# AdaLN-conditioned attention, feed-forward and gated mixture-of-experts transformer block

A Trainium2 kernel in raw Bass, and a series of changes to it. Each change is traced through the code, then its result is given.

The kernel gives each engine its own instruction stream, and every order between engines is a counted semaphore. The sync engine streams weights and token groups into SBUF. The pool engine (and once the vector engine) splits the attention, feed-forward and expert weights into a high part and a remainder, and the tensor engine forms the products with these weights from three matmuls each. Attention runs over 8 head groups and 4 token groups of 512 tokens, then the feed-forward part, then the experts as 28 chunks of 128 hidden rows in 7 weight groups. In the expert part the scalar and vector engines turn the `GATE`, `UP` and `COMB` banks into hidden values, `down` accumulates four chunks per unit in the two `DOWN` banks, and `add_down` adds each unit into `acc`. At the end the tensor engine transposes `acc` by token group, and the vector engine adds the input before the store.

## The inputs

The reference program's inputs, by name, type and shape:

~~~text
x: float32 [16, 128, 256]
cond_2048: float32 [16, 256]
L0_cond_ada_w: float32 [256, 1536]
L0_cond_ada_b: float32 [1536]
L0_cond_qkv_w: float32 [256, 6144]
L0_cond_qkv_b: float32 [6144]
L0_cond_out_w: float32 [2048, 256]
L0_cond_out_b: float32 [256]
L0_cond_ffn_w1: float32 [256, 1024]
L0_cond_ffn_b1: float32 [1024]
L0_cond_ffn_w2: float32 [1024, 256]
L0_cond_ffn_b2: float32 [256]
L0_ffn_router_w: float32 [16, 256]
L0_ffn_w_gate: float32 [16, 256, 176]
L0_ffn_w_up: float32 [16, 256, 176]
L0_ffn_w_down: float32 [16, 176, 256]
L0_ffn_sh_gate: float32 [256, 704]
L0_ffn_sh_up: float32 [256, 704]
L0_ffn_sh_down: float32 [704, 256]
L0_ffn_sh_gate_w: float32 [256, 1]
~~~

## The kernel

This version passes the check below. Parts that the changes do not touch are left out, as marked.

~~~python
import concourse.bass as bass
from concourse import mybir
from contextlib import ExitStack
B, T, D = 16, 128, 256
H, DH = 16, 128
MLP = 1024
E, TOPK, I_MOE, I_SH = 16, 4, 176, 704
P = 128
KD = D // P
N = 512
TG = B * T // N
BG = N // T
HG = 2
NHG = H // HG
UNITS = NHG * TG
BODY = 2 * TG
SCALE = DH ** -0.5
LN_EPS = 1e-6
F1 = MLP // P
HID = E * I_MOE + I_SH
CH = -(-HID // P)
CG = 4
NCG = CH // CG
EG = E + 1
SELK = 32 + EG
LAG = 2
def adaln_moe_kernel(nc, x, condT, ada_w, bias, bqk, bv, wqkv, wo, w1, w2, router, wgu, wd, sel, ident, out):
    f32 = mybir.dt.float32
    f32r = mybir.dt.float32r
    ALU = mybir.AluOpType
    ACT = mybir.ActivationFunctionType
    AX = mybir.AxisListType
    ADA_B, OUT_B, B1, B2 = 0, 12, 14, 22
    SHIFT1, SCALE1, GATE1, SHIFT2, SCALE2, GATE2 = 0, 2, 4, 6, 8, 10
    x_tok_view = x.rearrange("(g b t) d -> g t b d", b=BG, t=T)
    out_view = out.rearrange("(g b t) d -> g t b d", b=BG, t=T)
    with ExitStack() as ctx:
        def sb(name, shape, dt=f32):
            return ctx.enter_context(nc.sbuf_tensor(name, shape, dt))
        def sem(name):
            return ctx.enter_context(nc.semaphore(name))
# ... lines 42 to 69 left out
        mhalf = sb("mhalf", [P, BG])
        ones = sb("ones", [P, 1])
        rmax = sb("rmax", [P, 2, BG])
        negm = sb("negm", [P, 2, BG])
        rsum = sb("rsum", [P, 2, BG])
        rinv = sb("rinv", [P, 2, BG])
        ada_w_sb = acc[:, :, 0:1536]
        x_in = work[:, 0:2048].rearrange("p (r b d) -> p r b d", r=2, b=BG)
        xhat1 = work[:, 2048:4096].rearrange("p (r b d) -> p r b d", r=2, b=BG)
        mod1 = work[:, 4096:6144].rearrange("p (r k n) -> p r k n", r=2, k=KD)
# ... lines 80 to 97 left out
        def rt(i, n):
            return work[:, 4096 + 512 * i:4096 + 512 * i + B * n].rearrange("p (b e) -> p b e", b=B)
        logits = sb("logits", [P, B, EG])
        shifted, expd, pr, top, rest, comb = rt(0, E), rt(1, EG), rt(2, E), rt(3, 8), rt(4, E), rt(5, EG)
# ... lines 102 to 107 left out
        bank = [ctx.enter_context(nc.psum_tensor(f"bank{i}", [P, N], f32)) for i in range(8)]
        PROJ, SC, PT, OB, OP = bank[0:2], bank[2:4], bank[4], bank[5], bank[6:8]
        GATE, UP, COMB, DOWN = bank[0:2], bank[2:4], bank[4:6], bank[6:8]
        s_load = sem("s_load")
        s_x = [sem("s_x0"), sem("s_x1")]
        s_raw = [sem("s_raw0"), sem("s_raw1")]
        s_w1raw, s_w2raw = sem("s_w1raw"), sem("s_w2raw")
        s_graw = sem("s_graw")
        s_pool = sem("s_pool")
        s_act = sem("s_act")
        s_v = sem("s_v")
# ... lines 119 to 121 left out
        s_rstd = sem("s_rstd")
        s_xhat = sem("s_xhat")
        s_xT = sem("s_xT")
        s_mod = sem("s_mod")
# ... lines 126 to 142 left out
        s_acc = sem("s_acc")
        s_clr = sem("s_clr")
        s_w12 = sem("s_w12")
        s_xt2 = sem("s_xt2")
# ... lines 147 to 160 left out
        s_comb = sem("s_comb")
        s_cT = sem("s_cT")
        s_ch = sem("s_ch")
        s_cl = sem("s_cl")
        s_wgu = sem("s_wgu")
        s_wdn = sem("s_wdn")
        s_wg = sem("s_wg")
        s_t1 = sem("s_t1")
        s_hl = sem("s_hl")
        s_czero = sem("s_czero")
        s_gu = sem("s_gu")
        s_g = sem("s_g")
        s_sil = sem("s_sil")
        s_hw = sem("s_hw")
        s_hh3 = sem("s_hh3")
        s_hl3 = sem("s_hl3")
        s_d = sem("s_d")
        s_da = sem("s_da")
        s_xf = [sem("s_xf0"), sem("s_xf1")]
        s_fT = sem("s_fT")
        s_fin = sem("s_fin")
        s_out = [sem("s_out0"), sem("s_out1")]
        PARTS = ((0, 0), (0, 1), (1, 0))
        block = ctx.enter_context(nc.Block())
        def flat(ap):
            dims = " ".join("abcd"[:len(ap.shape) - 1])
            return ap.rearrange(f"p {dims} -> p ({dims})")
        def split(eng, halves, whole, done, own, high=None):
            high = s_pool if high is None else high
            hi, lo, whole = flat(halves[:, 0]), flat(halves[:, 1]), flat(whole)
            eng.tensor_tensor(hi, whole, ones[:, 0:1].to_broadcast(whole.shape), ALU.mult).then_inc(high, 1)
            eng.wait_ge(high, own)
            eng.tensor_tensor(lo, whole, hi.bitcast(f32), ALU.subtract).then_inc(done, 1)
        @block.sync
        def _(sp):
            sp.dma_start(cond_sb[:, :, :], condT).then_inc(s_load, 16)
            sp.dma_start(ada_w_sb, ada_w).then_inc(s_load, 16)
            sp.dma_start(bias_sb[:, :], bias).then_inc(s_load, 16)
            sp.dma_start(id_sb[:, :], ident).then_inc(s_load, 16)
            sp.dma_start(router_sb[:, :, :], router).then_inc(s_load, 16)
            def load_heads(hg, r):
                sp.dma_start(raw_qkv[r], wqkv[hg]).then_inc(s_raw[r], 16)
                sp.dma_start(raw_o[r], wo[hg]).then_inc(s_raw[r], 16)
                sp.dma_start(bqk_sb[:, r], bqk[hg]).then_inc(s_raw[r], 16)
                sp.dma_start(bv_sb[:, r], bv[hg].to_broadcast([P, HG * DH])).then_inc(s_raw[r], 16)
            def load_group(g):
                sp.dma_start(raw_gu, wgu[g]).then_inc(s_graw, 16)
                sp.dma_start(raw_d, wd[g]).then_inc(s_graw, 16)
                sp.dma_start(raw_sel, sel[g]).then_inc(s_graw, 16)
            load_heads(0, 0)
            for g in range(TG):
                if g >= 2:
                    sp.wait_ge(s_xhat, g - 1)
                sp.dma_start(x_in[:, g % 2], x_tok_view[g]).then_inc(s_x[g % 2], 16)
            load_heads(1, 1)
            with sp.Fori(1, NHG // 2) as it:
                for r in range(2):
                    sp.wait_ge(s_wo, 2 * it + (r - 1))
                    sp.wait_ge(s_vv, 16 * it + (8 * r - 8))
                    load_heads(2 * it + r, r)
            sp.wait_ge(s_wo, NHG)
            sp.dma_start(raw_w1, w1).then_inc(s_w1raw, 16)
            sp.dma_start(raw_w2, w2).then_inc(s_w2raw, 16)
            sp.wait_ge(s_w12, 2)
            load_group(0)
            sp.wait_ge(s_op, 2 * UNITS)
            for g in range(TG):
                if g >= 1:
                    sp.wait_ge(s_xt2, g)
                sp.dma_start(x_tok2, x_tok_view[g]).then_inc(s_x2in, 16)
            with sp.Fori(1, NCG) as g:
                sp.wait_ge(s_wg, g)
                load_group(g)
            sp.wait_ge(s_ch, 1)
            for g in range(TG):
                if g >= 2:
                    sp.wait_ge(s_fin, g - 1)
                sp.dma_start(x_fin[:, g % 2], x_tok_view[g]).then_inc(s_xf[g % 2], 16)
                if g >= 1:
                    sp.wait_ge(s_fin, g)
                    sp.dma_start(out_view[g - 1], y_fin[:, (g - 1) % 2]).then_inc(s_out[(g - 1) % 2], 16)
            sp.wait_ge(s_fin, TG)
            sp.dma_start(out_view[TG - 1], y_fin[:, (TG - 1) % 2]).then_inc(s_out[(TG - 1) % 2], 16)
            sp.wait_ge(s_out[0], 16 * TG // 2)
            sp.wait_ge(s_out[1], 16 * TG // 2)
        def split_group(eng, r, own, done=None):
            split(eng, wgu_hl[r], raw_gu.rearrange("p (k c g n) -> p k c g n", k=KD, c=CG, g=2), s_wgu, own, done)
            split(eng, wd_hl[r], raw_d.rearrange("p (c n) -> p c n", c=CG), s_wdn, own + 1, done)
            eng.tensor_copy(sel_r[r], raw_sel.rearrange("p (c n) -> p c n", c=CG)).then_inc(s_wg, 1)
        @block.gpsimd
        def _(pool):
            pool.memset(mhalf[:, :], -0.5).then_inc(s_pool, 1)
            pool.memset(ones[:, :], 1.0).then_inc(s_pool, 1)
            own = 2
            def inverse_root(g, r, own):
                pool.wait_ge(s_var, g + 1)
                pool.tensor_scalar(veps[:, r], mv[:, r, :, 1], LN_EPS, None, ALU.add).then_inc(s_pool, 1)
                pool.wait_ge(s_pool, own + 1)
                pool.tensor_tensor(rstd[:, r], veps[:, r], mhalf[:, :], ALU.pow).then_inc(s_rstd, 1)
                return own + 1
            for g in range(TG):
                if g >= 2:
                    pool.wait_ge(s_xhat, g - 1)
                own = inverse_root(g, g % 2, own)
                if g == 0:
                    pool.wait_ge(s_raw[0], 64)
                    split(pool, wqkv_hl[:, 0], raw_qkv[0], s_wq, own + 1)
                    own += 1
            split(pool, wo_hl[:, 0], raw_o[0], s_wo, own + 1)
            pool.wait_ge(s_ada_mm, 1)
            pool.memset(acc[:, :, :], 0.0).then_inc(s_clr, 1)
            pool.wait_ge(s_raw[1], 64)
            split(pool, wqkv_hl[:, 1], raw_qkv[1], s_wq, own + 2)
            split(pool, wo_hl[:, 1], raw_o[1], s_wo, own + 3)
            own += 3
            with pool.Fori(1, NHG // 2) as it:
                for r in range(2):
                    pool.wait_ge(s_raw[r], 64 * it + 64)
                    pool.wait_ge(s_pj, 48 * it + (24 * r - 24))
                    split(pool, wqkv_hl[:, r], raw_qkv[r], s_wq, 4 * it + (own - 4 + 2 * r + 1))
                    pool.wait_ge(s_op, 16 * it + (8 * r - 8))
                    split(pool, wo_hl[:, r], raw_o[r], s_wo, 4 * it + (own - 4 + 2 * r + 2))
            own += 4 * (NHG // 2 - 1)
            pool.wait_ge(s_w1raw, 16)
            split(pool, w1_hl, raw_w1, s_w12, own + 1)
            pool.wait_ge(s_w2raw, 16)
            split(pool, w2_hl, raw_w2, s_w12, own + 2)
            own += 2
            for g in range(TG):
                own = inverse_root(TG + g, 0, own)
            pool.wait_ge(s_t1, KD * TG)
            pool.memset(acc[:, :, :], 0.0).then_inc(s_clr, 1)
            pool.wait_ge(s_graw, 96)
            pool.wait_ge(s_f2, TG)
            split_group(pool, 1, own + 1)
            own += 2
            with pool.Fori(1, NCG // 2) as it:
                for r in range(2):
                    pool.wait_ge(s_graw, 96 * it + (48 * r + 48))
                    pool.wait_ge(s_d, 8 * it + (4 * r - 4))
                    split_group(pool, r, 4 * it + (own - 4 + 2 * r + 1))
            own += 4 * (NCG // 2 - 1)
            pool.wait_ge(s_graw, 48 * NCG)
            pool.wait_ge(s_d, TG * (NCG - 2))
            split_group(pool, 0, own + 1)
        def n_of(it, j, per, c):
            return per * BODY * it + (per * j + c)
        @block.scalar
        def _(act):
# ... lines 310 to 314 left out
            def project(it, j, tile):
                act.wait_ge(s_pj, n_of(it, j, 6, tile + 1))
                dst = (qT if tile < HG else kT)[:, j % 2, tile % HG]
                r = (j % BODY) // TG
                nc.scalar.activation(dst, PROJ[tile % 2][:, :], ACT.Identity,
                                     bias=bqk_sb[:, r, tile:tile + 1]).then_inc(s_qk, 1)
# ... lines 321 to 372 left out
            def chunk(k0, i):
                act.wait_ge(s_g, k0 + (i + 1))
                nc.scalar.activation(sil[:, i % 2], GATE[i % 2][:, :], ACT.Silu).then_inc(s_sil, 1)
                act.wait_ge(s_hw, k0 + (i + 1))
                nc.scalar.activation(hid_hl[:, i % 4, 0], hw[:, i % 2], ACT.Copy).then_inc(s_hh3, 1)
            act.wait_ge(s_czero, 1)
            for g in range(TG):
                act.wait_ge(s_cT, g + 1)
                nc.scalar.activation(comb_r[0:EG, N * g:N * g + N], bank[4 + g % 2][0:EG, :], ACT.Copy)\
                    .then_inc(s_ch, 1)
            with act.Fori(0, NCG // 2) as it:
                for i in range(2 * TG * CG):
                    chunk(2 * TG * CG * it, i)
            for i in range(TG * CG):
                chunk(2 * TG * CG * (NCG // 2), i)
        @block.vector
        def _(dve):
# ... lines 390 to 392 left out
            nc.vector.tensor_tensor(ada_sb[:, :, :], bank[0][:, 0:12 * B].rearrange("p (c b) -> p c b", b=B),
                                    bias_sb[:, ADA_B:ADA_B + 12].unsqueeze(2).to_broadcast([P, 12, B]),
                                    ALU.add).then_inc(s_v, 1)
            dve.wait_ge(s_v, 1)
# ... lines 397 to 401 left out
            def ada_of(c, g):
                return ada_sb[:, c, BG * g:BG * g + BG].unsqueeze(2).to_broadcast([P, BG, T])
            def by_batch(ap):
                return ap.rearrange("p (b t) -> p b t", b=BG)
            def statistics(source, r, own):
                for b in range(BG):
                    nc.vector.bn_stats(out=stats[:, b], in_=source(b)).then_inc(s_v, 1)
                dve.wait_ge(s_v, own + BG)
                for b in range(BG):
                    last = nc.vector.bn_aggr(out=mv[:, r, b], in_=stats[:, b])
                last.then_inc(s_var, 1)
                return own + BG
            def normalise(g, source, target, r):
                dve.wait_ge(s_rstd, g + 1)
                for b in range(BG):
                    last = nc.vector.tensor_scalar(target[:, b], source(b), mv[:, r, b, 0:1], rstd[:, r, b:b + 1],
                                                   ALU.subtract, ALU.mult)
                last.then_inc(s_xhat, 1)
            def modulate(g, turned, target, scale, shift, own):
                for c in range(KD):
                    nc.vector.tensor_tensor(by_batch(target[:, c]), by_batch(turned[c][:, :]), ada_of(scale + c, g),
                                            ALU.mult).then_inc(s_v, 1)
                    dve.wait_ge(s_v, own + 1)
                    nc.vector.tensor_tensor(by_batch(target[:, c]), by_batch(target[:, c]), ada_of(shift + c, g),
                                            ALU.add).then_inc(s_mod, 1)
                    own += 1
                return own
            def low_half(target, whole, high):
                return nc.vector.tensor_tensor(target, whole, high.bitcast(f32), ALU.subtract)
            def first_part(g, own):
                dve.wait_ge(s_x[g % 2], 16 * (g // 2 + 1))
                own = statistics(lambda b: x_in[:, g % 2, b], g % 2, own)
                normalise(g, lambda b: x_in[:, g % 2, b], xhat1[:, g % 2], g % 2)
                return own
            def second_part(g, own):
                dve.wait_ge(s_xT, g + 1)
                own = modulate(g, bank[2 + 2 * (g % 2):4 + 2 * (g % 2)], mod1[:, g % 2], SCALE1, SHIFT1, own)
                for c in range(KD):
                    dve.wait_ge(s_x1h, KD * g + c + 1)
                    low_half(tok_hl[:, 1, c, N * g:N * g + N], mod1[:, g % 2, c], tok_hl[:, 0, c, N * g:N * g + N])\
                        .then_inc(s_x1l, 1)
                return own
# ... lines 444 to 448 left out
            def head(it, j, base):
                for m in range(2):
                    dve.wait_ge(s_s, n_of(it, j, 2, m + 1))
                    nc.vector.tensor_reduce(rmax[:, m], SC[m][:, :].rearrange("p (i n) -> p i n", i=4), AX.X, ALU.max)\
                        .then_inc(s_v, 1)
                    dve.wait_ge(s_v, n_of(it, j, 4, base + m + 1))
                    nc.vector.tensor_scalar(negm[:, m], rmax[:, m], -SCALE, None, ALU.mult).then_inc(s_negm, 1)
                normal(it, j, base, 0)
            def normal(it, j, base, m):
                dve.wait_ge(s_exp, n_of(it, j, 2, m + 1))
                nc.vector.reciprocal(rinv[:, m], rsum[:, m]).then_inc(s_v, 1)
                dve.wait_ge(s_v, n_of(it, j, 4, base + 3 + m))
                nc.vector.tensor_tensor(probs[:, m], probs[:, m], rinv[:, m].unsqueeze(2).to_broadcast([P, 4, T]),
                                        ALU.mult).then_inc(s_pn, 1)
            def add_projection(it, j):
                g = j % TG
                for m in range(KD):
                    dve.wait_ge(s_op, n_of(it, j, 2, m + 1))
                    here = acc[:, m, N * g:N * g + N]
                    nc.vector.tensor_tensor(here, OP[m][:, :], here, ALU.add).then_inc(s_acc, 1)
            def project_v(it, j, tile):
                dve.wait_ge(s_pj, n_of(it, j, 6, 4 + tile + 1))
                r = (j % BODY) // TG
                nc.vector.tensor_tensor(v_sb[:, j % 2, 2 * tile:2 * tile + 2],
                                        PROJ[tile][:, :].rearrange("p (b n) -> p b n", b=2),
                                        bv_sb[:, r].unsqueeze(1).to_broadcast([P, 2, HG * DH]), ALU.add)\
                    .then_inc(s_vv, 1)
            def tail(it, j, base, more):
                normal(it, j, base, 1)
                for m in range(2):
                    dve.wait_ge(s_oh, n_of(it, j, 2, m + 1))
                    low_half(o_hl[:, 1, :, 256 * m:256 * m + 256], OB[:, :].rearrange("p (h n) -> p h n", h=HG),
                             o_hl[:, 0, :, 256 * m:256 * m + 256]).then_inc(s_ol, 1)
                    if more:
                        project_v(it, j + 1, m)
            dve.wait_ge(s_raw[0], 64)
            for tile in range(2):
                project_v(0, 0, tile)
            dve.wait_ge(s_clr, 1)
            base = own
            head(0, 0, base)
# ... lines 490 to 508 left out
            for g in range(TG):
                cols = slice(N * g, N * g + N)
                for c in range(KD):
                    nc.vector.scalar_tensor_tensor(out=by_batch(yT[:, c]), in0=by_batch(acc[:, c, cols]),
                                                   scalar=bias_sb[:, OUT_B + c:OUT_B + c + 1], in1=ada_of(GATE1 + c, g),
                                                   op0=ALU.add, op1=ALU.mult).then_inc(s_t1, 1)
                    dve.wait_ge(s_t1, KD * g + c + 1)
                    dve.wait_ge(s_xt2, g + 1)
                    nc.vector.tensor_tensor(yT[:, c], bank[2 + c][:, :], yT[:, c], ALU.add).then_inc(s_y, 1)
                dve.wait_ge(s_yt, g + 1)
                def source(b):
                    return bank[4 + b // 2][:, D * (b % 2):D * (b % 2) + D]
                own = statistics(source, 0, own)
                normalise(TG + g, source, xhat2, 0)
# ... lines 523 to 527 left out
                for c in range(F1):
                    dve.wait_ge(s_fh, F1 * g + c + 1)
                    low_half(hid_hl[:, c % 4, 1], gel[:, c % 2], hid_hl[:, c % 4, 0]).then_inc(s_fl, 1)
                    if g == 0 and c == 0:
                        dve.wait_ge(s_graw, 48)
                        split_group(nc.vector, 0, own + 1, done=s_v)
                        own += 2
                dve.wait_ge(s_f2, g + 1)
                for c in range(KD):
                    nc.vector.scalar_tensor_tensor(out=by_batch(part[:, c]), in0=by_batch(bank[6 + c][:, :]),
                                                   scalar=bias_sb[:, B2 + c:B2 + c + 1], in1=ada_of(GATE2 + c, g),
                                                   op0=ALU.add, op1=ALU.mult).then_inc(s_v, 1)
                    own += 1
                    dve.wait_ge(s_v, own)
# ... lines 542 to 550 left out
            def step(ins, own):
                ins.then_inc(s_v, 1)
                dve.wait_ge(s_v, own + 1)
                return own + 1
            def small(i):
                return r_small[:, i]
            def along(ap, n):
                return ap.unsqueeze(2).to_broadcast([P, B, n])
            dve.wait_ge(s_log, TG)
            own = step(nc.vector.tensor_reduce(small(0), logits[:, :, 0:E], AX.X, ALU.max), own)
            nc.vector.tensor_tensor(shifted, logits[:, :, 0:E], along(small(0), E), ALU.subtract).then_inc(s_re, 1)
            dve.wait_ge(s_rx, 1)
            own = step(nc.vector.tensor_reduce(small(1), expd[:, :, 0:E], AX.X, ALU.add), own)
            own = step(nc.vector.reciprocal(small(2), small(1)), own)
            own = step(nc.vector.tensor_tensor(pr, expd[:, :, 0:E], along(small(2), E), ALU.mult), own)
            for b in range(B):
                last = nc.vector.max(out=top[:, b], in_=pr[:, b])
# ... lines 568 to 575 left out
            own = step(nc.vector.reciprocal(small(5), small(4)), own)
            own = step(nc.vector.tensor_tensor(pr, pr, rest, ALU.subtract), own)
            nc.vector.tensor_tensor(comb[:, :, 0:E], pr, along(small(5), E), ALU.mult)
            own = step(nc.vector.tensor_scalar(small(6), expd[:, :, E], 1.0, None, ALU.add), own)
            nc.vector.reciprocal(comb[:, :, E], small(6)).then_inc(s_comb, 1)
            dve.wait_ge(s_f2, TG)
            nc.vector.memset(comb_r.bitcast(f32), 0.0).then_inc(s_czero, 1)
            for g in range(TG):
                dve.wait_ge(s_ch, g + 1)
                low_half(comb_r[32:32 + EG, N * g:N * g + N], bank[4 + g % 2][0:EG, :],
                         comb_r[0:EG, N * g:N * g + N]).then_inc(s_cl, 1)
            def chunk(k0, i):
                dve.wait_ge(s_sil, k0 + (i + 1))
                nc.vector.tensor_tensor(gu[:, i % 2], UP[i % 2][:, :], sil[:, i % 2], ALU.mult).then_inc(s_gu, 1)
                dve.wait_ge(s_gu, k0 + (i + 1))
                nc.vector.tensor_tensor(hw[:, i % 2], COMB[i % 2][:, :], gu[:, i % 2], ALU.mult).then_inc(s_hw, 1)
                dve.wait_ge(s_hh3, k0 + (i + 1))
                low_half(hid_hl[:, i % 4, 1], hw[:, i % 2], hid_hl[:, i % 4, 0]).then_inc(s_hl3, 1)
            def add_down(u0, u):
                dve.wait_ge(s_d, u0 + (u + 1))
                for c in range(KD):
                    here = acc[:, c, N * (u % TG):N * (u % TG) + N]
                    nc.vector.tensor_tensor(here, DOWN[c][:, :], here, ALU.add).then_inc(s_da, 1)
            dve.wait_ge(s_clr, 2)
            dve.sem_inc(s_da, 1)
            chunk(0, 0)
            with dve.Fori(0, NCG // 2) as it:
                for i in range(2 * TG * CG):
                    chunk(2 * TG * CG * it, i + 1)
                    if i % CG == CG - 1:
                        add_down(2 * TG * it, i // CG)
            k0, u0 = 2 * TG * CG * (NCG // 2), 2 * TG * (NCG // 2)
            for i in range(TG * CG):
                if i + 1 < TG * CG:
                    chunk(k0, i + 1)
                if i % CG == CG - 1:
                    add_down(u0, i // CG)
            for g in range(TG):
                dve.wait_ge(s_fT, g + 1)
                dve.wait_ge(s_xf[g % 2], 16 * (g // 2 + 1))
                if g >= 2:
                    dve.wait_ge(s_out[g % 2], 16)
                for m in range(2):
                    last = nc.vector.tensor_tensor(y_fin[:, g % 2, 2 * m:2 * m + 2],
                                                   bank[2 * (g % 2) + m][:, :].rearrange("p (b d) -> p b d", b=2),
                                                   x_fin[:, g % 2, 2 * m:2 * m + 2], ALU.add)
                last.then_inc(s_fin, 1)
        @block.tensor
        def _(pe):
            def exact(out_ap, stationary, moving, start, stop):
                for i, (s, m) in enumerate(PARTS):
                    last = nc.tensor.matmul(out_ap, stationary(s), moving(m), start=start and i == 0,
                                            stop=stop and i == len(PARTS) - 1)
                return last
            pe.wait_ge(s_load, 80)
            for c in range(12):
# ... lines 632 to 635 left out
            def turn_tokens(source, target):
                for c in range(KD):
                    for b in range(BG):
                        last = nc.tensor.transpose(target[c][:, T * b:T * b + T], source(b, c), id_sb[:, :])
                return last
            for g in range(TG):
                pe.wait_ge(s_xhat, g + 1)
                if g >= 2:
                    pe.wait_ge(s_mod, KD * (g - 1))
                turn_tokens(lambda b, c: xhat1[:, g % 2, b, c * P:c * P + P],
                            bank[2 + 2 * (g % 2):4 + 2 * (g % 2)]).then_inc(s_xT, 1)
            def project(it, j, tile):
                g, r = j % TG, (j % BODY) // TG
                if g == 0 and tile == 0:
                    pe.wait_ge(s_wq, (BODY // TG) * it + (j // TG + 1))
                first = isinstance(it, int) and it == 0 and j == 0
                if tile < 2:
                    if not first:
                        pe.wait_ge(s_vv, n_of(it, j, 2, tile - 1))
                else:
# ... lines 656 to 669 left out
            def scores(it, j, m):
                if m == 0:
                    pe.wait_ge(s_qk, n_of(it, j, 4, 4))
                if not (isinstance(it, int) and it == 0 and j == 0):
                    pe.wait_ge(s_exp, n_of(it, j, 2, m - 1))
                for b in range(2):
                    for h in range(HG):
                        i, col = HG * b + h, T * (2 * m + b)
                        last = nc.tensor.matmul(SC[m][:, i * T:i * T + T], qT[:, j % 2, h, col:col + T],
                                                kT[:, j % 2, h, col:col + T], start=True, stop=True)
                last.then_inc(s_s, 1)
            def turn_probs(it, j, m):
                pe.wait_ge(s_pn, n_of(it, j, 2, m + 1))
                if m == 1 or not (isinstance(it, int) and it == 0 and j == 0):
                    pe.wait_ge(s_pt, n_of(it, j, 2, m))
                for i in range(4):
                    last = nc.tensor.transpose(PT[:, i * T:i * T + T], probs[:, m, i], id_sb[:, :])
                last.then_inc(s_t, 1)
            def values(it, j, m):
                pe.wait_ge(s_pt, n_of(it, j, 2, m + 1))
                if m == 0:
                    pe.wait_ge(s_vv, n_of(it, j, 2, 2))
                if m == 1 or not (isinstance(it, int) and it == 0 and j == 0):
                    pe.wait_ge(s_ol, n_of(it, j, 2, m))
                for b in range(2):
                    for h in range(HG):
                        col = (2 * h + b) * T
                        last = nc.tensor.matmul(OB[:, col:col + T], v_sb[:, j % 2, 2 * m + b, h * DH:h * DH + DH],
                                                probsT[:, m, HG * b + h], start=True, stop=True)
                last.then_inc(s_av, 1)
            def output(it, j):
                g, r = j % TG, (j % BODY) // TG
                if g == 0:
                    pe.wait_ge(s_wo, (BODY // TG) * it + (j // TG + 1))
                pe.wait_ge(s_ol, n_of(it, j, 2, 2))
                for c in range(KD):
                    if not (isinstance(it, int) and it == 0 and j == 0):
                        pe.wait_ge(s_acc, n_of(it, j, 2, c - 1) if c else n_of(it, j, 2, -1))
                    for h in range(HG):
                        last = exact(OP[c][:, :], lambda s: wo_hl[:, r, s, h, c * P:c * P + P],
                                     lambda s: o_hl[:, s, h, :], h == 0, h == HG - 1)
                    last.then_inc(s_op, 1)
            def first_half(it, j, more):
                scores(it, j, 0)
                if more:
                    project(it, j + 1, 0)
                scores(it, j, 1)
# ... lines 717 to 750 left out
            for g in range(TG):
# ... lines 752 to 763 left out
                last.then_inc(s_yt, 1)
                pe.wait_ge(s_xhat, TG + g + 1)
                turn_tokens(lambda b, c: xhat2[:, b, c * P:c * P + P], bank[2:4]).then_inc(s_xT, 1)
                pe.wait_ge(s_x1l, KD * (TG + g + 1))
                if g:
                    pe.wait_ge(s_h, KD * g)
                def up(c):
                    k = F1 * g + c
                    if k >= 2:
                        pe.wait_ge(s_gel, k - 1)
                    for s in range(KD):
                        last = exact(bank[c % 2][:, :], lambda i: w1_hl[:, i, s, c * P:c * P + P],
                                     lambda i: x2_hl[:, i, s], s == 0, s == KD - 1)
                    last.then_inc(s_f1, 1)
# ... lines 778 to 789 left out
                    for c in range(KD):
                        last = nc.tensor.matmul(bank[4][:, EG * b:EG * b + EG], hT[:, c, T * b:T * b + T],
                                                router_sb[:, c], start=c == 0, stop=c == KD - 1)
                last.then_inc(s_rl, 1)
            def gate_up(k0, g0, i):
                r, g, c = (i // (TG * CG)) % 2, (i // CG) % TG, i % CG
                if i % (TG * CG) == 0:
                    pe.wait_ge(s_wg, g0 + (i // (TG * CG) + 1))
                later = not (isinstance(k0, int) and k0 + i < 2)
                if later:
                    pe.wait_ge(s_sil, k0 + (i - 1))
                for o, banks in enumerate((GATE, UP)):
                    if o == 1 and later:
                        pe.wait_ge(s_hw, k0 + (i - 1))
                    for k in range(KD):
                        exact(banks[i % 2][:, :], lambda s: wgu_hl[r][:, s, k, c, o],
                              lambda s: tok_hl[:, s, k, N * g:N * g + N], k == 0, k == KD - 1)
            def combine(i):
                r, g, c = (i // (TG * CG)) % 2, (i // CG) % TG, i % CG
                nc.tensor.matmul(COMB[i % 2][:, :], sel_r[r][:, c], comb_r[0:SELK, N * g:N * g + N],
                                 start=True, stop=True).then_inc(s_g, 1)
            def down(k0, u0, i):
                r, c = (i // (TG * CG)) % 2, i % CG
                pe.wait_ge(s_hl3, k0 + (i + 1))
                if c == 0:
                    pe.wait_ge(s_da, KD * u0 + (KD * (i // CG) + 1))
                for m in range(KD):
                    last = exact(DOWN[m][:, :], lambda s: wd_hl[r][:, s, c, m * P:m * P + P],
                                 lambda s: hid_hl[:, i % 4, s], c == 0, c == CG - 1)
                if c == CG - 1:
                    last.then_inc(s_d, 1)
            pe.wait_ge(s_hl, KD * TG)
            for i in range(LAG):
                gate_up(0, 0, i)
            pe.wait_ge(s_comb, 1)
            pe.wait_ge(s_log, TG)
            for g in range(TG):
                if g >= 2:
                    pe.wait_ge(s_cl, g - 1)
                for b in range(BG):
                    last = nc.tensor.transpose(bank[4 + g % 2][0:EG, T * b:T * b + T], comb[:, BG * g + b], id_sb[:, :])
                last.then_inc(s_cT, 1)
            pe.wait_ge(s_cl, TG)
            for i in range(LAG):
                combine(i)
            body = 2 * TG * CG
            with pe.Fori(0, NCG // 2) as it:
                for i in range(body):
                    gate_up(body * it, 2 * it, i + LAG)
                    combine(i + LAG)
                    down(body * it, 2 * TG * it, i)
            k0, g0 = body * (NCG // 2), 2 * (NCG // 2)
            for i in range(TG * CG):
                if i + LAG < TG * CG:
                    gate_up(k0, g0, i + LAG)
                    combine(i + LAG)
                down(k0, g0 * TG, i)
            pe.wait_ge(s_hw, CH * TG)
            for g in range(TG):
                pe.wait_ge(s_da, KD * (TG * (NCG - 1) + g + 1) + 1)
                if g >= 2:
                    pe.wait_ge(s_fin, g - 1)
                for b in range(BG):
                    for c in range(KD):
                        col = D * (b % 2) + P * c
                        tok = N * g + T * b
                        last = nc.tensor.transpose(bank[2 * (g % 2) + b // 2][:, col:col + P], acc[:, c, tok:tok + T],
                                                   id_sb[:, :])
                last.then_inc(s_fT, 1)
def kernel(x, cond_2048, L0_cond_ada_w, L0_cond_ada_b, L0_cond_qkv_w, L0_cond_qkv_b, L0_cond_out_w, L0_cond_out_b,
           L0_cond_ffn_w1, L0_cond_ffn_b1, L0_cond_ffn_w2, L0_cond_ffn_b2, L0_ffn_router_w, L0_ffn_w_gate,
           L0_ffn_w_up, L0_ffn_w_down, L0_ffn_sh_gate, L0_ffn_sh_up, L0_ffn_sh_down, L0_ffn_sh_gate_w):
    import numpy as np
    import concourse.bacc as bacc
    from concourse.bass_utils import run_bass_kernel_spmd
    def a(v):
        return np.asarray(v)
    def by_slice(w):
        k, n = w.shape
        return w.reshape(k // P, P, n).transpose(1, 0, 2)
    def columns(b):
        return a(b).reshape(-1, P).T
    def hidden(experts, shared, axis):
        pad = np.zeros((CH * P - HID, D), np.float32)
        e = a(experts).transpose(1, 0, 2).reshape(D, E * I_MOE).T if axis == 2 else a(experts).reshape(E * I_MOE, D)
        s = a(shared).T if axis == 2 else a(shared)
        return np.concatenate([e, s, pad], 0)
    qkv = a(L0_cond_qkv_w).reshape(KD, P, 3, NHG, HG * DH).transpose(3, 1, 0, 2, 4)
    qkv_b = a(L0_cond_qkv_b).reshape(3, NHG, HG, DH)
    gate = hidden(L0_ffn_w_gate, L0_ffn_sh_gate, 2).reshape(NCG, CG, P, KD, P)
    up = hidden(L0_ffn_w_up, L0_ffn_sh_up, 2).reshape(NCG, CG, P, KD, P)
    gu = np.stack([gate, up], 0).transpose(1, 5, 4, 2, 0, 3)
    down = hidden(L0_ffn_w_down, L0_ffn_sh_down, 1).reshape(NCG, CG, P, D).transpose(0, 2, 1, 3)
    sel = np.zeros((SELK, CH * P), np.float32)
    for row in range(HID):
        e = min(row // I_MOE, E)
        sel[e, row] = sel[32 + e, row] = 1.0
    ins = {
# ... lines 888 to 898 left out
        "router": by_slice(np.concatenate([a(L0_ffn_router_w).T, a(L0_ffn_sh_gate_w)], 1)),
        "wgu": gu.reshape(NCG, P, KD * CG * 2 * P),
        "wd": down.reshape(NCG, P, CG * D),
        "sel": sel.reshape(SELK, NCG, CG * P).transpose(1, 0, 2),
        "ident": np.eye(P, dtype=np.float32),
    }
    nc = bacc.Bacc("TRN2", target_bir_lowering=False, num_devices=1)
    arrays, args = {}, []
    for name, v in ins.items():
        v = np.ascontiguousarray(v)
        arrays[f"in_{name}"] = v
        args.append(nc.dram_tensor(f"in_{name}", v.shape, mybir.dt.from_np(v.dtype), kind="ExternalInput").ap())
    args.append(nc.dram_tensor("out_y", (B * T, D), mybir.dt.float32, kind="ExternalOutput").ap())
    adaln_moe_kernel(nc, *args)
    r = run_bass_kernel_spmd(nc, [arrays], core_ids=[0])
    return r.results[0]["out_y"].reshape(B, T, D)
~~~

## The check

Each version is built for the chip and then run in the instruction-level simulator with its race detector on. The run must end, and the outputs must be finite and agree with the reference within bounds. A version can fail by a data race (a PSUM bank conflict among them), a semaphore race, a deadlock, NaN or inf, wrong values, a read of memory that it has not written, or a refusal by the build. The simulator fills memory that was never written with NaN and refuses most reads of bytes that still belong to an earlier tile.

## Change 1, to the kernel above

~~~diff
--- before.py
+++ after.py
@@ -597,7 +597,6 @@
                     here = acc[:, c, N * (u % TG):N * (u % TG) + N]
                     nc.vector.tensor_tensor(here, DOWN[c][:, :], here, ALU.add).then_inc(s_da, 1)
             dve.wait_ge(s_clr, 2)
-            dve.sem_inc(s_da, 1)
             chunk(0, 0)
             with dve.Fori(0, NCG // 2) as it:
                 for i in range(2 * TG * CG):
~~~

The change removes the vector engine's `dve.sem_inc(s_da, 1)` ahead of its first `chunk`, and leaves every wait on `s_da` as it was. Two things are to be checked: whether the last transposes' wait for `KD * (TG * (NCG - 1) + g + 1) + 1` is within the total that `add_down` supplies, and whether the first wait on `s_da` in `down` can be met before any `add_down` has run.

With the line gone, the only printed increments of `s_da` are the two that each call of `add_down` makes, one per `c`. The vector loop makes 3 passes of 8 units and the tail adds 4, so 28 units give 56. The last group's transposes ask for 2 * (24 + 3 + 1) + 1 = 57, one more than exists. That wait stands behind the whole expert loop on the tensor engine, so a wait in `down` is reached first.

In the first pass `down` with `i` = 0 waits for `KD * u0 + (KD * (i // CG) + 1)` = 1 while `s_da` is 0. The tensor engine has by then issued `combine` for chunks 0, 1 and 2, so `s_g` stops at 3. The scalar engine's chunk 3 needs `s_g` at 4, and the vector engine's chunk 3 needs `s_sil` at 4.

The first `add_down` stands behind the vector's chunk 4 and itself needs `s_d` at 1. The first increment of `s_d` comes from `down` of chunk 3, which stands behind the parked wait. The circle is closed.

Verdict: it deadlocks.

Result: the version deadlocked.

~~~text
DeadlockException: Deadlock detected!
simulate(): machine quiescent with 23 timeline(s) still parked — deadlock:
  core 0 I-1142: parked on SemWait { wait: SyncWait { sync_type: semaphore, id: 164, ant_name: Some("s_g"), wait_mode: sem_ge_reg, wait_value: None, wait_reg: Some("Activation_tmp_1139") }, receive_overhead_ns: 8 }
  core 0 I-1144: parked on DeviceAcquire { device: Engine { engine: Activation, component: WAIT_STAGE }, role: OTHER, parts: DeviceParts { mask: 65535, mode: 0 } }
  core 0 I-1146: parked on DeviceAcquire { device: Engine { engine: Activation, component: WAIT_STAGE }, role: OTHER, parts: DeviceParts { mask: 65535, mode: 0 } }
[cut]
~~~

## Change 2, to the kernel above

~~~diff
--- before.py
+++ after.py
@@ -250,8 +250,7 @@
         @block.gpsimd
         def _(pool):
             pool.memset(mhalf[:, :], -0.5).then_inc(s_pool, 1)
-            pool.memset(ones[:, :], 1.0).then_inc(s_pool, 1)
-            own = 2
+            own = 1
             def inverse_root(g, r, own):
                 pool.wait_ge(s_var, g + 1)
                 pool.tensor_scalar(veps[:, r], mv[:, r, :, 1], LN_EPS, None, ALU.add).then_inc(s_pool, 1)
@@ -277,8 +276,10 @@
                 for r in range(2):
                     pool.wait_ge(s_raw[r], 64 * it + 64)
                     pool.wait_ge(s_pj, 48 * it + (24 * r - 24))
+                    pool.wait_ge(s_clr, 1)
                     split(pool, wqkv_hl[:, r], raw_qkv[r], s_wq, 4 * it + (own - 4 + 2 * r + 1))
                     pool.wait_ge(s_op, 16 * it + (8 * r - 8))
+                    pool.wait_ge(s_clr, 1)
                     split(pool, wo_hl[:, r], raw_o[r], s_wo, 4 * it + (own - 4 + 2 * r + 2))
             own += 4 * (NHG // 2 - 1)
             pool.wait_ge(s_w1raw, 16)
~~~

The change removes the memset of `ones`, starts the pool's `own` at 1, and adds two waits on `s_clr` in the pool's loop over head groups. Two things are to be checked: whether every `s_pool` wait computed from `own` equals the count of increments issued by then, and whether `ones` holds 1.0 before `split` reads it as a factor.

One memset now leaves `s_pool` at 1, and `own` starts at 1. The `veps` instruction of group 0 raises the count to 2 and the pool waits for `own + 1` = 2; the first `split` raises it to 3 and waits for 3. Nine increments precede the head loop, whose first wait is 4 + (9 - 4 + 0 + 1) = 10. The later waits follow from `own` in the same way, so the counts agree. Both added waits are met, because the pool's own memset of `acc` raises `s_clr` ahead of that loop.

`ones = sb("ones", [P, 1])` is a buffer of its own, and the removed memset was the only printed write to it. `split` still multiplies `whole` by `ones[:, 0:1].to_broadcast(whole.shape)`. The pool reaches this for `raw_qkv[0]` at `g == 0`, after `pool.wait_ge(s_raw[0], 64)`, which covers only the four DMAs of `load_heads(0, 0)`.

The multiply therefore reads a factor that was never written.

Verdict: it reads memory that it has not written, or goes out of bounds.

Result: the version read memory that it had not written, or went out of bounds.

~~~text
RuntimeError: Attempt to read data for sbuf tensor ones (id: 26) accessed memory that's uninitialized
~~~

## Change 3, to the kernel above

~~~diff
--- before.py
+++ after.py
@@ -597,7 +597,6 @@
                     here = acc[:, c, N * (u % TG):N * (u % TG) + N]
                     nc.vector.tensor_tensor(here, DOWN[c][:, :], here, ALU.add).then_inc(s_da, 1)
             dve.wait_ge(s_clr, 2)
-            dve.sem_inc(s_da, 1)
             chunk(0, 0)
             with dve.Fori(0, NCG // 2) as it:
                 for i in range(2 * TG * CG):
@@ -811,8 +810,8 @@
             def down(k0, u0, i):
                 r, c = (i // (TG * CG)) % 2, i % CG
                 pe.wait_ge(s_hl3, k0 + (i + 1))
-                if c == 0:
-                    pe.wait_ge(s_da, KD * u0 + (KD * (i // CG) + 1))
+                if c == 0 and not (isinstance(u0, int) and u0 + i // CG == 0):
+                    pe.wait_ge(s_da, KD * (u0 + i // CG))
                 for m in range(KD):
                     last = exact(DOWN[m][:, :], lambda s: wd_hl[r][:, s, c, m * P:m * P + P],
                                  lambda s: hid_hl[:, i % 4, s], c == 0, c == CG - 1)
@@ -846,7 +845,7 @@
                 down(k0, g0 * TG, i)
             pe.wait_ge(s_hw, CH * TG)
             for g in range(TG):
-                pe.wait_ge(s_da, KD * (TG * (NCG - 1) + g + 1) + 1)
+                pe.wait_ge(s_da, KD * (TG * (NCG - 1) + g + 1))
                 if g >= 2:
                     pe.wait_ge(s_fin, g - 1)
                 for b in range(BG):
~~~

The change removes the initial `dve.sem_inc(s_da, 1)`, lowers the waits on `s_da` by one, and skips the wait in `down` where the unit is a Python zero. Two things are to be checked: whether the wait in `down` on the loop's first pass is met with `s_da` still at zero, and whether each lowered wait still covers every `add_down` that reads `DOWN` or updates `acc` before its reuse.

The loop calls `down` with `u0` = `2 * TG * it`, where `it` is the run-time index of `pe.Fori`, so the wait stays. At `it` = 0 and `i` = 0 it asks for 0, which a semaphore at zero meets. The vector engine's earlier reads of banks 6 and 7 for `part` are each followed by `dve.wait_ge(s_v, own)`. `pe.wait_ge(s_hl3, k0 + (i + 1))` needs the vector's later chunk 0, so the first `DOWN` write follows those reads.

For unit u the wait asks for 2u. Units 0 to u - 1 add two each, and unit u cannot add yet, because its `s_d` increment stands behind this very wait. The count 2u therefore means that both `DOWN` reads of every earlier unit are complete.

The last loop waits for 50, 52, 54 and 56. The first three were already met in `down` for units 25, 26 and 27, and 56 is the total of 28 units. Unit 24 + g is the last to update group g of `acc`, so each transpose reads finished sums.

Verdict: it passes the check.

Result: the version passed the check.

## Change 4, on top of change 3

~~~diff
--- before.py
+++ after.py
@@ -845,7 +845,7 @@
                 down(k0, g0 * TG, i)
             pe.wait_ge(s_hw, CH * TG)
             for g in range(TG):
-                pe.wait_ge(s_da, KD * (TG * (NCG - 1) + g + 1))
+                pe.wait_ge(s_da, KD * (TG * (NCG - 1) + g + 1) + 1)
                 if g >= 2:
                     pe.wait_ge(s_fin, g - 1)
                 for b in range(BG):
~~~

The change raises by one the `s_da` count that the tensor engine waits for before it transposes each group of `acc` at the end. Two things are to be checked: whether the count for the last group is within the total that `add_down` gives `s_da`, and whether the counts for the earlier groups are reached by `add_down` without depending on the transposes that they hold back.

In the version it starts from, `s_da` begins at zero and only `add_down` raises it, by `KD` = 2 per unit. The vector loop runs 3 passes of 32 chunks with one unit per 4 chunks, which makes 24 units, and the tail makes 4 more. The total is 28 * 2 = 56. For `g` = 3 the new wait asks for 2 * (24 + 3 + 1) + 1 = 57, and no line is left to supply the missing one.

For `g` = 0, 1 and 2 the waits are 51, 53 and 55. Every `down` precedes this loop on the tensor engine, and every `add_down` precedes `dve.wait_ge(s_fT, g + 1)` on the vector engine. The adds need nothing from the transposes, so the count climbs to 56 and these three groups pass.

At `g` = 3 the tensor engine parks and `s_fT` stays at 3. The vector engine waits for 4, so `s_fin` stays at 3, and `sp.wait_ge(s_fin, TG)` needs 4. The last group is never stored, and the run cannot end.

Verdict: it deadlocks.

Result: the version deadlocked.

~~~text
DeadlockException: Deadlock detected!
simulate(): machine quiescent with 5 timeline(s) still parked — deadlock:
  The program has branches, so an instruction said to be still to come may never run.
  Core 0: PE is stuck at I-6565 (EventSemaphore, just before kernel.py:855): s_da (Sem170) is 56 and must be >= 57. Everything found on this core that adds to it has run; DVE I-2847 (TensorTensor, kernel.py:598) is the last in program order.
  Core 0: ACT is stuck at I-6580 (EventSemaphore, just after kernel.py:377): barrier_Pool_Activation_PE_DVE_SP_release (Sem97) is 0 and must be >= 1. PL I-6589 (EventSemaphore) would add 4, but comes 1 instruction after I-6588, where PL is stuck.
[cut]
~~~
